# A change to a kernel

A Trainium2 kernel in raw Bass. Each change is traced through the code before it is run; then its result is given, and at the end why.

## The inputs

The reference program's inputs, by name, type and shape:

~~~text
x: float32 [8, 256, 256]
ctx_1024: float32 [8, 77, 256]
fside_BxS2_0: float32 [8, 77]
mask_BxS2_bk0: bool [8, 77]
g_xattn: float32 [4]
g_ffn: float32 [4]
L0_xattn_Wq: float32 [256, 256]
L0_xattn_bq: float32 [256]
L0_xattn_Wk: float32 [256, 256]
L0_xattn_bk: float32 [256]
L0_xattn_Wv: float32 [256, 256]
L0_xattn_bv: float32 [256]
L0_ffn_gate_w: float32 [8, 256]
L0_ffn_gate_bias: float32 [8]
L0_ffn_w1: float32 [8, 256, 256]
L0_ffn_w3: float32 [8, 256, 256]
L0_ffn_w2: float32 [8, 256, 256]
L0_ffn_sw1: float32 [512, 256]
L0_ffn_sw3: float32 [512, 256]
L0_ffn_sw2: float32 [256, 512]
L1_xattn_Wq: float32 [256, 256]
L1_xattn_Wk: float32 [256, 256]
L1_xattn_Wv: float32 [256, 256]
L1_xattn_Wo: float32 [256, 256]
L1_ffn_centroids: float32 [8, 256]
L1_ffn_ln_g: float32 [8, 256]
L1_ffn_ln_b: float32 [8, 256]
L1_ffn_w1: float32 [8, 256, 1024]
L1_ffn_b1: float32 [8, 1024]
L1_ffn_w2: float32 [8, 1024, 256]
L1_ffn_b2: float32 [8, 256]
L2_xattn_ln_x_g: float32 [256]
L2_xattn_ln_x_b: float32 [256]
L2_xattn_ln_l_g: float32 [256]
L2_xattn_ln_l_b: float32 [256]
L2_xattn_q_gamma: float32 [64]
L2_xattn_k_gamma: float32 [64]
L2_xattn_W_q: float32 [256, 256]
L2_xattn_W_kv: float32 [256, 512]
L2_xattn_W_out: float32 [256, 256]
L2_xattn_b_out: float32 [256]
L2_ffn_Ws1: float32 [256, 128]
L2_ffn_Ws2: float32 [128, 256]
L2_ffn_W1: float32 [8, 256, 128]
L2_ffn_W2: float32 [8, 128, 256]
L2_ffn_Wr: float32 [256, 8]
L3_xattn_Wq: float32 [256, 256]
L3_xattn_bq: float32 [256]
L3_xattn_Wkv: float32 [256, 512]
L3_xattn_bkv: float32 [512]
L3_xattn_Wp: float32 [256, 256]
L3_xattn_bp: float32 [256]
L3_ffn_Wg: float32 [256, 8]
L3_ffn_bg: float32 [8]
L3_ffn_We: float32 [8, 256, 256]
L3_ffn_be: float32 [8, 256]
~~~

## The kernel

This version passes the check below. Parts that the changes do not touch are left out, as marked.

~~~python
from contextlib import ExitStack
import concourse.bass as bass
import numpy as np
from concourse import mybir
F32 = mybir.dt.float32
BF16 = mybir.dt.bfloat16
I32 = mybir.dt.int32
U8 = mybir.dt.uint8
ALU = mybir.AluOpType
ACT = mybir.ActivationFunctionType
AX_X = mybir.AxisListType.X
P = 128
# ... lines 13 to 15 left out
TPB = SEQ // P
# ... lines 17 to 22 left out
def wait(eng, sem, value):
    if isinstance(value, int) and value <= 0:
        return
    eng.wait_ge(sem, value)
def wait_apart(eng, sem, value, passed):
    wait(eng, sem, value)
    eng.sem_inc(passed, 1)
def steps(eng, n, body):
    body(0)
    with eng.Fori(1, n - 1) as i:
# ... lines 33 to 36 left out
def batches(eng, body):
    body(0, 3)
    body(1, 3)
    with eng.Fori(2, BATCH - 3) as b:
# ... lines 41 to 43 left out
def each_batch(eng, body):
# ... lines 45 to 52 left out
class Chip:
    def __init__(self, nc, ctx):
# ... lines 55 to 62 left out
        self.bank = ctx.enter_context(nc.psum_tensor("bank", [P, 8, 512], F32))
        self.ctxT = sb("ctxT", [P, KD, CTX], F32)
        self.room = sb("room", [P, ROOM], F32)
        self.mask = sb("mask", [P, CTX], U8)
        self.logits = Logits(self)
# ... lines 68 to 73 left out
    def sb(self, name, shape, dt):
        return self.ctx.enter_context(self.nc.sbuf_tensor(name, shape, dt))
class Logits:
    def __init__(self, chip):
        self.chip, self.taken = chip, 0
        self.weights = chip.sb("gate_weights", [P, KD, EXPERTS], F32)
# ... lines 80 to 82 left out
    def tile(self, pe):
        t, self.taken = self.taken, self.taken + 1
        for k in range(KD):
            last = pe.matmul(self.out[:, t * EXPERTS:(t + 1) * EXPERTS], self.chip.xnT[:, k, t * P:(t + 1) * P],
                             self.weights[:, k, :], start=(k == 0), stop=(k == KD - 1))
# ... lines 88 to 97 left out
class Stage:
    def __init__(self, chip, name, ctx):
        self.chip, self.nc, self.name, self.ctx = chip, chip.nc, name, ctx
    def sb(self, name, shape, dt=F32):
        return self.ctx.enter_context(self.nc.sbuf_tensor(f"{self.name}_{name}", shape, dt))
# ... lines 103 to 106 left out
class LentStage(Stage):
# ... lines 108 to 110 left out
    def sb(self, name, shape, dt=F32):
        words = int(np.prod(shape[1:])) // (2 if dt == BF16 else 1)
        for n, area in enumerate(self.areas):
            at = self.used[n]
            if at + words <= area.shape[1]:
                self.used[n] += words
                room = area[0:shape[0], at:at + words]
                if dt != F32:
                    room = room.bitcast(dt)
                axes = ["a", "b", "c"][:len(shape) - 1]
                return room.rearrange(f"p ({' '.join(axes)}) -> p {' '.join(axes)}", **dict(zip(axes, shape[1:])))
# ... lines 122 to 164 left out
        self.chip, self.banks, self.depth = st.chip, banks, depth
# ... lines 166 to 183 left out
        before = t - self.depth + 1
# ... lines 185 to 213 left out
    def tensor(self, pe, t, u):
        pe.wait_ge(self.main.normed, t + 1)
        wait(pe, self.copied, t - len(self.banks) + 1)
        for k in range(KD):
            last = pe.transpose(self.banks[u % len(self.banks)][:, k * P:(k + 1) * P], self.xn[:, u, k * P:(k + 1) * P],
                                self.chip.ident[:, :])
        last.then_inc(self.transposed, 1)
# ... lines 221 to 225 left out
        bank = self.banks[u % len(self.banks)]
# ... lines 227 to 237 left out
        self.norm, self.per = norm, norm.depth // 2
# ... lines 239 to 241 left out
    def vector(self, dve, before=lambda g: None):
# ... lines 243 to 252 left out
    def tensor(self, pe, tiles=range(TILES)):
        for t in tiles:
            self.norm.tensor(pe, t, t % self.norm.depth)
# ... lines 256 to 258 left out
class Loads:
    def __init__(self, chip, name):
        self.chip, self.at, self.copies = chip, 0, []
        self.logits_at = 0, 0
        self.loaded = chip.nc.alloc_semaphore(name=f"{name}_loaded")
    def place(self, dram, *shape, parts=P):
        n = int(np.prod(shape))
        room = self.chip.room[0:parts, self.at:self.at + n]
        self.at += n
        assert self.at <= ROOM
        if len(shape) == 2:
            room = room.rearrange("p (k n) -> p k n", k=shape[0])
        if dram is not None:
            self.copy(room, dram)
        return room
    def copy(self, room, dram):
        self.copies.append((room, dram))
    def weights(self, dram):
        return self.place(load_rows(dram), KD, dram.shape[1])
    def sync(self, sp):
        for room, dram in self.copies:
            sp.dma_start(room, dram).then_inc(self.loaded, 16)
# ... lines 281 to 290 left out
    def start(self):
        self.chip.finished.append(self.loaded)
        self.chip.logits.place(*self.logits_at)
        return len(self.copies)
class Clearing:
    def __init__(self, st, scratch, strips, part=0, parts=1):
        slots = scratch.rows.rearrange("(p r) d -> p (r d)", p=P)
        size = slots.shape[1] // parts
        self.slots = slots[:, part * size:(part + 1) * size]
# ... lines 300 to 304 left out
    def sync(self, sp, n):
        sp.wait_ge(self.zeros_ready, 1)
        sp.dma_start(self.slots[:, span(n, self.width)], self.zeros[:, :]).then_inc(self.cleared, 16)
# ... lines 308 to 315 left out
        norm = NextNorm(st, [chip.bank[:, n, :] for n in (6, 7)], depth=8)
# ... lines 317 to 366 left out
class ContextOfOneHead(Loads):
    HALF = CTX // 2
    def __init__(self, chip, a, ctx):
        super().__init__(chip, "l0x")
        pre = "L0_xattn_"
        self.w = {n: self.weights(a[pre + n]) for n in ("Wk", "Wv", "Wq")}
        self.bias = {n: self.place(a[pre + n], KD) for n in ("bq", "bk")}
        self.bv = self.place(a[pre + "bv"].partition_broadcast(KEYS), DIM, parts=KEYS)
        self.copy(chip.logits.weights[:, :, :], load_rows(a["L0_ffn_gate_w"]))
# ... lines 376 to 381 left out
    def ready(self, eng):
        eng.wait_ge(self.loaded, 16 * len(self.copies))
# ... lines 384 to 409 left out
def single_head_attention(chip, given, feed):
    nc = chip.nc
    with ExitStack() as ctx:
        st = Stage(chip, "l0x", ctx)
        bank = chip.bank
# ... lines 415 to 418 left out
        norm = NextNorm(st, [bank[:, 7, :]], keep=chip.keep)
# ... lines 420 to 440 left out
        def _(sp):
            def chunk(i, u):
                feed.sync(sp, i, u)
                clearing.sync(sp, 2 * i + u)
            pairs(sp, feed.chunks, chunk)
            clearing.finish(sp)
        @block.tensor
        def _(pe):
# ... lines 449 to 470 left out
            def batch(b, ahead):
# ... lines 472 to 479 left out
                else:
                    chip.logits.some(pe, 4, norm)
# ... lines 482 to 495 left out
            for u in range(TPB):
                chip.logits.some(pe, 4, norm)
# ... lines 498 to 577 left out
class HeadsAhead(Loads):
    HALF = CTX // 2
    def __init__(self, chip, a, layer):
# ... lines 581 to 585 left out
        self.w = {n: self.weights(a[pre + n]) for n in ("Wk", "Wv", "Wq", "Wo")}
        marks = self.place(a["row_marks"], 9)
        self.parity, self.part_rows, self.bias_marks = marks[:, 0:2], marks[:, 2:6], marks[:, 6:9]
        if self.key_bias:
            self.bias = self.place(a["key_bias"].partition_broadcast(P), CTX)
            self.bias_columns = self.place(a["key_bias_columns"], BATCH, parts=KEYS)
        else:
            self.bq, self.bk = self.place(a[pre + "bq"], KD), self.place(a[pre + "bk"], KD)
            self.bv = self.place(a[pre + "bv"].partition_broadcast(KEYS), DIM, parts=KEYS)
            self.bo = self.place(a[pre + "bp"].partition_broadcast(P), DIM)
        self.copy(chip.logits.weights[:, :, :], load_rows(a["L1_ffn_centroids" if layer == 1 else "L3_ffn_Wg"]))
# ... lines 597 to 616 left out
    def place_values(self, room):
        self.values = room
        self.v_pairs = room.rearrange("p (g r n) -> p g r n", r=2, n=2 * HEAD)
# ... lines 620 to 658 left out
    def tensor_queries(self, pe, norm, batches=range(1)):
# ... lines 660 to 707 left out
class RowNorm:
    def __init__(self, st, bank, keep_again=None, share=None):
        self.chip, self.bank, self.keep_again, self.share = st.chip, bank, keep_again, share
# ... lines 711 to 740 left out
    def gpsimd(self, pool, b):
# ... lines 742 to 744 left out
        widths, rstd, negated, offset = (room[:, at, :] for room in (self.widths, self.rstd, self.negated, self.offset))
# ... lines 746 to 763 left out
        parts = 1
        pool.tensor_tensor(negated[:, :, 0:kinds], rstd, self.signs[:, 0:1].unsqueeze(1).to_broadcast(shape),
                           ALU.mult).then_inc(self.negated_ready, 1)
        if kinds == 2:
            parts = 2
            pool.tensor_tensor(negated[:, :, 2:3], rstd[:, :, 0:1], self.signs[:, 2:3].unsqueeze(1).to_broadcast([P, TPB, 1]),
                               ALU.mult).then_inc(self.negated_ready, 1)
        pool.wait_ge(self.negated_ready, parts * b + parts)
# ... lines 772 to 781 left out
        act.activation(nth(self.keep_again, t), nth(self.chip.x, t), ACT.Identity, scale=self.column(self.rstd, t, 1),
                       bias=self.column(self.offset, t, 1)).then_inc(self.kept, 1)
# ... lines 784 to 786 left out
        act.activation(nth(self.chip.x, t), nth(self.chip.x, t), ACT.Identity, scale=self.column(self.whole, t, 0),
                       bias=self.column(self.offset, t, 2)).then_inc(self.shared, 1)
# ... lines 789 to 797 left out
    def tensor(self, pe, t):
        pe.wait_ge(self.applied, t + 1)
        wait(pe, self.copied, t)
        for k in range(KD):
            last = pe.transpose(self.bank[:, k * P:(k + 1) * P], self.xn[:, self.slot(t), k * P:(k + 1) * P],
                                self.chip.ident[:, :])
        last.then_inc(self.transposed, 1)
# ... lines 805 to 808 left out
def multi_head_attention(chip, given, layer, gate, norm_args, feed, store=None, areas=()):
    nc = chip.nc
    key_bias = given.key_bias
    with ExitStack() as ctx:
        st = LentStage(chip, f"l{layer}x", ctx, areas)
        bank = chip.bank
# ... lines 815 to 820 left out
        norm = RowNorm(st, n_bank, **norm_args(st))
# ... lines 822 to 828 left out
        parts = st.sb("max_parts", [P, TPB, P], BF16)
# ... lines 830 to 873 left out
        def _(pe):
            def project_q(b, parts=range(KD)):
# ... lines 876 to 879 left out
                for m in parts:
# ... lines 881 to 903 left out
            def turn_max(b):
                pe.wait_ge(parts_ready, b + 1)
                wait(pe, norm.copied, TPB * (b - 3))
                for u in range(TPB):
                    last = pe.matmul(m_bank[:, u * P:(u + 1) * P], parts[:, u, :], ident[:, :], start=True, stop=True)
# ... lines 909 to 950 left out
            def logits(n, turned):
                pe.wait_ge(norm.copied, turned)
                for _ in range(n):
                    chip.logits.tile(pe)
# ... lines 955 to 976 left out
                shift(b, 0)
                if b == 0:
                    fill(b, 0)
                else:
                    attend(b - 1, 1)
                for u in range(TPB):
                    find(b + 1, u)
                    if b < 2:
                        fill(b, 1 + u)
                    else:
                        if b >= 3:
                            norm.tensor(pe, TPB * (b - 3) + u)
                        project_out(b - 2, u)
                shift(b, 1)
                turn_max(b + 1)
                attend(b, 0)
                if b == 1:
                    project_q(6 if key_bias else 7)
                if b == 2 and key_bias:
                    project_q(7)
            shift(last_b, 0)
            attend(last_b - 1, 1)
            shift(last_b, 1)
            t = TPB * (last_b - 3)
            for u in range(TPB):
                norm.tensor(pe, t + u)
                project_out(last_b - 2, u)
            attend(last_b, 0)
            attend(last_b, 1)
            for u in range(TPB):
                project_out(last_b - 1, u)
            logits(3, t + TPB)
            for u in range(TPB):
                norm.tensor(pe, t + TPB + u)
# ... lines 1011 to 1019 stand in the diff
        def _(act):
            def copy_q(b):
                act.wait_ge(q_projected, b - first_q + 1)
                if key_bias:
                    act.activation(qT[:, :, span(b, SEQ)], q_bank.rearrange("p (m n) -> p m n", m=KD), ACT.Copy).then_inc(q_ready, 1)
                else:
                    for m in range(KD):
                        last = act.activation(qT[:, m, span(b, SEQ)], q_bank[:, m * SEQ:(m + 1) * SEQ], ACT.Identity,
                                              bias=bq[:, m:m + 1])
                    last.then_inc(q_ready, 1)
            def exponents(b, c):
                act.wait_ge(shifted, KD * b + c + 1)
                wait(act, attended, KD * (b - 1) + c + 1)
                act.activation(probsT[:, c, :].rearrange("p (j n) -> p j n", j=QUARTERS), s_banks[0:KEYS, :, :],
                               ACT.Exp, scale=HEAD ** -0.5,
                               bias=given.bias_columns[:, b:b + 1] if key_bias else 0.0).then_inc(probs_ready, 1)
            def keep_and_share(b):
                if key_bias:
                    for t in range(TPB * b, TPB * b + TPB):
                        norm.scalar_keep(act, t)
                        norm.scalar_share(act, t)
            if not key_bias:
                copy_q(1)
            for b in range(last_b):
                exponents(b, 0)
                if b == 0 and not key_bias:
                    copy_q(2)
                    copy_q(3)
                if b >= 3:
                    for u in range(TPB):
                        norm.scalar_apply(act, TPB * (b - 3) + u)
                if b == 1:
                    copy_q(4 if key_bias else 5)
                feed.high(act, b, 0)
                if b == 1:
                    copy_q(5 if key_bias else 6)
                elif b == 0 and not key_bias:
# ... lines 1057 to 1166 left out
        def _(pool):
# ... lines 1168 to 1174 left out
            def split_max(b):
                pool.wait_ge(max_ready, TPB * b + TPB)
                wait(pool, parts_turned, b)
                places = parts[:, :, :].rearrange("p u (j s) -> p (u j) s", j=QUARTERS)[:, :, 0:4 * PARTS_OF_MAX].rearrange(
# ... lines 1179 to 1185 left out
            pool.memset(parts[:, :, :], 0.0).then_inc(parts_cleared, 1)
# ... lines 1187 to 1212 left out
V_SLOTS = 4
KEYS_BEHIND = 3
def latent_loads(chip, a):
    loads = Loads(chip, "l2x")
    pre = "L2_xattn_"
    loads.context = loads.place(a["context"].rearrange("(b k) d -> k b d", b=BATCH), BATCH, DIM, parts=KEYS)
    loads.context_g, loads.context_b = loads.place(a[pre + "ln_x_g"], KD), loads.place(a[pre + "ln_x_b"], KD)
    loads.b_out = loads.place(a[pre + "b_out"].partition_broadcast(P), DIM)
    loads.w_kv, loads.w_q, loads.w_out = (loads.weights(a[pre + n]) for n in ("W_kv", "W_q", "W_out"))
# ... lines 1222 to 1226 left out
    loads.copy(chip.logits.weights[:, :, :], load_rows(a["L2_ffn_Wr"]))
    return loads
def latent_attention(chip, given):
    nc = chip.nc
    gate, both = 2, 2 * DIM
    with ExitStack() as ctx:
        st = Stage(chip, "l2x", ctx)
        bank = chip.bank
# ... lines 1235 to 1237 left out
        norm = NextNorm(st, [n_bank])
# ... lines 1239 to 1294 left out
        def _(pe):
# ... lines 1296 to 1375 left out
            def attend(b, m):
# ... lines 1377 to 1380 left out
                for k in range(1 + TPB):
                    for n, at in enumerate(halves):
                        h = 2 * m + n
                        if k == 0:
                            values, weights = c_v[:, b, h * L2_HEAD:(h + 1) * L2_HEAD], probsT[0:KEYS, h, 0, :]
                        else:
                            col = (k - 1) * DIM + h * L2_HEAD
                            values, weights = v[:, b % V_SLOTS, col:col + L2_HEAD], probsT[:, h, k, :]
                        last = pe.matmul(o_bank[at, m * SEQ:(m + 1) * SEQ], values, weights,
# ... lines 1390 to 1415 left out
            def scores_or_logits(b, i, ahead):
                if ahead >= 1:
                    scores(b + 1, i)
                else:
                    pe.wait_ge(probs_ready, SH * BATCH)
                    chip.logits.some(pe, 2, norm)
# ... lines 1422 to 1457 left out
            chip.logits.some(pe, 1, norm)
            norm.tensor(pe, TILES - 2 * TPB + 1, 1)
            project_out(BATCH - 1, 0)
            chip.logits.some(pe, 1, norm)
            project_out(BATCH - 1, 1)
            chip.logits.some(pe, 3, norm)
# ... lines 1464 to 1466 left out
        def _(act):
# ... lines 1468 to 1563 left out
            def batch(b, ahead):
                first, second = is_step(b, 0), is_step(b, 1)
                copy_probsT(b, 0)
                if not first:
# ... lines 1568 to 1570 left out
                if not (first or second):
                    norm.scalar(act, TPB * b - 2 * TPB, 0)
                for u in range(TPB):
# ... lines 1574 to 1577 left out
                    if u == 1 and not (first or second):
# ... lines 1579 to 1796 left out
class Chain:
    def __init__(self, eng, sem):
        self.eng, self.sem, self.count = eng, sem, 0
    def __call__(self, instruction):
        self.count += 1
        instruction.then_inc(self.sem, 1)
        self.eng.wait_ge(self.sem, self.count)
class Feed:
    def __init__(self, st, dram, high, low, chunk, name="", smalls=None):
        self.dram, self.high_part, self.low_part, self.chunk, self.smalls = dram, high, low, chunk, smalls
        self.chunks = dram.shape[1] // chunk
        self.staging = st.sb(f"{name}staging", [P, 2, chunk])
# ... lines 1809 to 1811 left out
    def sync(self, sp, i, u):
        c = 2 * i + u
        wait(sp, self.low_ready, c - 1)
        sp.dma_start(self.staging[:, u, :], self.dram[:, span(c, self.chunk)]).then_inc(self.loaded[u], 16)
    def sync_all(self, sp, between=lambda i: None):
# ... lines 1817 to 1823 left out
    def high(self, act, i, u):
        c = 2 * i + u
        act.wait_ge(self.loaded[u], 16 * i + 16)
        act.activation(self.high_part[:, span(c, self.chunk)], self.staging[:, u, :],
                       ACT.Copy).then_inc(self.high_ready, 1)
    def low(self, eng, i, u):
        c = 2 * i + u
        eng.wait_ge(self.high_ready, c + 1)
        eng.tensor_tensor(self.low_part[:, span(c, self.chunk)], self.staging[:, u, :],
                          self.high_part[:, span(c, self.chunk)], ALU.subtract).then_inc(self.low_ready, 1)
def pairs(eng, n, body):
# ... lines 1835 to 1837 left out
    steps(eng, n // 2, pair)
# ... lines 1839 to 1849 left out
def relu_square_experts(chip, a, ahead):
    nc = chip.nc
    gate = 4 + 2
    with ExitStack() as ctx:
        st = Stage(chip, "l2f", ctx)
        bank = chip.bank
        norm = NextNorm(st, [bank[:, n, :] for n in (6, 7)], depth=8)
# ... lines 1857 to 1859 left out
        logits, rest, work = (sb(n, [P, TILES, EXPERTS]) for n in ("logits", "rest", "work"))
        first, prob = sb("first", [P, TILES, EXPERTS]), sb("prob", [P, TILES, EXPERTS])
# ... lines 1862 to 1877 left out
        def if_routed(eng, body):
            eng.wait_ge(count_ready, 1)
            n = eng.value_load(count[0:1, 0:1])
            with eng.If(n != 0):
                body()
        with nc.Block() as block:
# ... lines 1884 to 1899 left out
            def _(pe):
                chip.logits.rest(pe, logits_ready)
# ... lines 1902 to 1973 left out
            def _(dve):
# ... lines 1975 to 1978 left out
                chain(dve.tensor_copy(logits[:, :, :], chip.logits.out.rearrange(
                    "p (t e) -> p t e", t=TILES)))
                pick_largest(dve, chain, logits, order, first, work, column)
                chain(dve.tensor_reduce(top[:, :], logits[:, :, :], AX_X, ALU.max))
                chain(dve.scalar_tensor_tensor(out=rest[:, :, :], in0=first[:, :, :], scalar=-HIDE, in1=logits[:, :, :],
# ... lines 1984 to 1992 left out
                chain(dve.tensor_tensor(prob[:, :, :], first[:, :, :], wide(second), ALU.mult))
# ... lines 1994 to 2042 left out
def linear_experts(chip, a, high, low, smalls, out):
    nc = chip.nc
    gate = 4 + 3
    with ExitStack() as ctx:
        st = Stage(chip, "l3f", ctx)
        bank = chip.bank
# ... lines 2049 to 2053 left out
        first, second = (sb(n, [P, TILES, EXPERTS]) for n in ("first", "second"))
# ... lines 2055 to 2080 left out
        def _(pe):
            chip.logits.rest(pe, logits_ready)
# ... lines 2083 to 2149 left out
        def _(dve):
# ... lines 2151 to 2156 left out
            chain(dve.tensor_tensor(gates[:, :, :], chip.logits.out.rearrange(
# ... lines 2158 to 2165 left out
            pick_largest(dve, chain, gates, order, first, work, column)
            chain(dve.scalar_tensor_tensor(out=rest[:, :, :], in0=first[:, :, :], scalar=-HIDE, in1=gates[:, :, :],
                                           op0=ALU.mult, op1=ALU.add))
            pick_largest(dve, chain, rest, order, second, work, column)
            chain(dve.tensor_tensor(first[:, :, :], first[:, :, :], second[:, :, :], ALU.add))
            chain(dve.tensor_tensor(gates[:, :, :], gates[:, :, :], first[:, :, :], ALU.mult))
# ... lines 2172 to 2218 left out
class Scratch:
    def __init__(self, nc, name, rows, results):
        self.rows = nc.dram_tensor(f"{name}_rows", [rows, DIM], F32, kind="Internal").ap()
# ... lines 2222 to 2240 left out
        self.earlier, self.ones = sb("earlier", [P, P], BF16), sb("ones", [P, P], BF16)
        self.starts = sb("starts", [P, TILES])
        self.before = sb("before", [P, EXPERTS, EXPERTS])
# ... lines 2244 to 2266 left out
    def tensor(self, pe, rank_bank, count_bank):
        pe.wait_ge(self.chosen_ready, 1)
        every = self.chosen[:, :, :].rearrange("p t e -> p (t e)")
        width = TILES * EXPERTS
        pe.matmul(rank_bank[:, 0:width], self.earlier[:, :], every, start=True, stop=False)
        for s in range(1, TILES):
            pe.matmul(rank_bank[:, s * EXPERTS:width], self.ones[:, :], every[:, 0:width - s * EXPERTS],
                      start=False, stop=(s == TILES - 1))
        pe.matmul(count_bank[:, 0:EXPERTS], self.ones[:, :], self.sum_parts[:, :], start=True,
                  stop=True).then_inc(self.ranked, 1)
# ... lines 2277 to 2323 left out
class SlotTokens:
    def __init__(self, st, big, sort, scratch):
# ... lines 2326 to 2328 left out
        self.lanes, self.firsts, self.tile_rows, self.row, self.spare = (
# ... lines 2330 to 2361 left out
    def tensor(self, pe, bank):
        width = 3 * self.sort.tiles
        self.sums = bank[:, 0:width].rearrange("p (c n) -> p c n", c=3)
        for t in range(TILES):
            if t % (TILES // 2) == 0:
                pe.wait_ge(self.lows_ready, t // (TILES // 2) + 1)
            last = pe.matmul(bank[:, 0:width], self.lows[:, t, :], self.spread[:, t, :, :].rearrange("p c n -> p (c n)"),
                             start=(t == 0), stop=(t == TILES - 1))
        last.then_inc(self.summed, 1)
# ... lines 2371 to 2378 left out
    def vector_target(self, dve, chain, bank):
        n = self.sort.tiles
        chain(dve.tensor_tensor(self.place[:, :], bank[:, 2 * n:3 * n], self.spare, ALU.mult))
        chain(dve.tensor_tensor(self.token[:, :], self.token[:, :], self.spare, ALU.add))
# ... lines 2383 to 2391 left out
def expert_part(weights, e, at, width):
    return weights[:, bass.ds(e, 1), :].rearrange("p a n -> p (a n)")[:, at:at + width]
PARTS = 3
BLOCKS_EARLY = 5
class SharedExperts:
# ... lines 2397 to 2399 left out
    def __init__(self, st, weights, half_gate):
        self.chip, self.weights, self.half_gate = st.chip, weights, half_gate
        self.bank = st.chip.bank
# ... lines 2403 to 2411 left out
    def up(self, pe, n, s):
        width = self.WIDTH
        pe.wait_ge(self.x_low_ready, n + 1)
        for c in range(self.CHUNKS):
            wait(pe, self.hidden_ready, self.CHUNKS * (n - 1) + c + 1)
            for branch in range(2):
                i = 0
                for x, w in ((self.x_high, 0), (self.x_low, 0), (self.x_high, 1)):
                    for k in range(KD):
                        i += 1
                        at = k * 4 * DIM + branch * 2 * DIM + c * P
                        last = pe.matmul(self.bank[:, c, branch * width:(branch + 1) * width],
                                         self.weights[w][:, at:at + P], x[:, s, k, :],
                                         start=(i == 1), stop=(i == PARTS * KD))
            last.then_inc(self.h_ready, 1)
    def down(self, pe, n, s):
        pe.wait_ge(self.low_ready, self.CHUNKS * n + self.CHUNKS)
        for j in range(self.TILES_EACH):
            pe.wait_ge(self.out_free, self.TILES_EACH * n + j + 1)
            i = 0
            for h, w in ((self.hidden_high, 0), (self.hidden_low, 0), (self.hidden_high, 1)):
                for c in range(self.CHUNKS):
                    i += 1
                    at = 8 * DIM + c * DIM
                    last = pe.matmul(self.bank[:, 4 + j, 0:DIM], h[:, s, c, j * P:(j + 1) * P],
                                     self.weights[w][:, at:at + DIM], start=(i == 1), stop=(i == PARTS * self.CHUNKS))
# ... lines 2438 to 2480 left out
    def pairs(self, eng, n, body):
        with eng.Fori(0, n) as i:
            for s in (1, 0):
                body(2 * i + 2 - s, s)
def silu_experts(chip, a, weights, ahead):
    nc = chip.nc
    gate = 4 + 0
    with ExitStack() as ctx:
        st = Stage(chip, "l0f", ctx)
        bank = chip.bank
# ... lines 2491 to 2493 left out
        split = weights[:, :, 0:experts_width].rearrange("p w (e n) -> p w e n", e=EXPERTS)
# ... lines 2495 to 2503 left out
        shared = SharedExperts(st, [weights[:, n, experts_width:] for n in range(2)], half_gate)
# ... lines 2505 to 2507 left out
        with nc.Block() as block:
# ... lines 2509 to 2517 left out
            def _(pe):
                chip.logits.rest(pe, logits_ready)
# ... lines 2520 to 2540 left out
            def _(dve):
# ... lines 2542 to 2548 left out
                logits = chip.logits.out.rearrange("p (t e) -> p t e", t=TILES)
                chain(dve.tensor_reduce(column[:, :], logits, AX_X, ALU.max))
                chain(dve.tensor_tensor(scores[:, :, :], logits, wide(column), ALU.subtract))
# ... lines 2552 to 2583 left out
        with ExitStack() as inner:
            st3 = LentStage(chip, "l0r", inner, [chip.room])
# ... lines 2586 to 2599 left out
            def _(pe):
                def up(i, q):
# ... lines 2602 to 2605 left out
                    for m in range(4):
                        s = 0
                        for x, w in ((lanes.high, 0), (lanes.low, 0), (lanes.high, 1)):
                            for k in range(KD):
                                s += 1
                                at = k * 2 * DIM + m * P
                                last = pe.matmul(bank[:, u, m * P:(m + 1) * P], placed.parts[w][:, q, at:at + P],
# ... lines 2613 to 2658 left out
class PlacedWeights:
    def __init__(self, st, split, width, slots, room=None):
        self.split, self.width, self.slots = split, width, slots
        self.room = room or st.sb("placed", [P, slots, 2, width], BF16)
        self.parts = [self.room[:, :, n, :] for n in range(2)]
        self.copied = [st.sem(f"placed{q}") for q in range(slots)]
    def copy(self, sp, lanes, i, q, e, released):
        slot = q % self.slots
        wait(sp, released, lanes.AHEAD * i + q - self.slots + 1)
        sp.dma_start(self.room[:, slot, :, :],
                     self.split[:, :, bass.ds(e, 1), 0:self.width].rearrange("p w a n -> p w (a n)")).then_inc(
            self.copied[slot], 16)
    def ready(self, pe, i, q):
        rounds = SlotLanes.AHEAD // self.slots
        pe.wait_ge(self.copied[q % self.slots], 16 * (rounds * i + q // self.slots) + 16)
class TileConstants:
# ... lines 2675 to 2686 left out
    def ready(self, eng, i, q):
        eng.wait_ge(self.loaded[q], 32 * i + 32)
class SlotLanes:
    AHEAD = 4
    def __init__(self, st, scratch, turn_bank, n, expert_of, packed_of, room=None, constants=None, behind=1):
        self.chip, self.scratch, self.turn_bank, self.n, self.behind = st.chip, scratch, turn_bank, n, behind
# ... lines 2693 to 2695 left out
        if room is None:
            room = sb("room", [P, 2 * self.AHEAD, DIM])
        self.rows, self.y = room[:, 0:self.AHEAD, :], room[:, self.AHEAD:2 * self.AHEAD, :]
# ... lines 2699 to 2713 left out
    def expert(self, eng, j):
        at = self.expert_of[0:1, j:j + 1] if isinstance(j, int) else self.expert_of[0:1, bass.ds(j, 1)]
        return eng.value_load(at, min_val=0, max_val=EXPERTS - 1)
# ... lines 2717 to 2722 left out
    def sync(self, sp, placed, released):
# ... lines 2724 to 2733 left out
        for q in range(self.AHEAD):
            load(0, q)
            if q < placed.slots:
                bring(0, q)
        def step(i):
            if placed.slots == self.AHEAD:
# ... lines 2740 to 2746 left out
            for q in range(self.AHEAD):
                if q in self.lanes_of(i + 1):
                    load(i + 1, q)
                next_i, next_q = i + (q + placed.slots) // self.AHEAD, (q + placed.slots) % self.AHEAD
# ... lines 2751 to 2769 left out
    def tensor_loop(self, pe, up, down):
# ... lines 2771 to 2779 left out
        def step(i):
            first = self.behind if is_step(i, 0) else 0
            here = self.lanes_of(i)
            for q in here:
# ... lines 2784 to 2788 left out
                if q >= first:
# ... lines 2790 to 2798 left out
    def y_stored(self, eng, i, q):
        wait(eng, self.stored[q], 16 * i)
    def quads(self, eng, split, body, finish):
# ... lines 2802 to 2811 left out
        steps(eng, self.groups, step)
# ... lines 2813 to 2851 left out
class TokenLanes(SlotLanes):
# ... lines 2853 to 2855 left out
    def sync(self, sp, placed, released, weights_ready, constants_free):
        first = [self.expert(sp, q) for q in range(placed.slots)]
        constants_free(sp)
        for q, e in enumerate(first):
            self.constants.load(sp, self, 0, q, e)
        sp.wait_ge(weights_ready, 1)
        for q, e in enumerate(first):
            placed.copy(sp, self, 0, q, e, released)
        def step(i):
            for q in range(self.AHEAD):
                next_i, next_q = i + (q + placed.slots) // self.AHEAD, (q + placed.slots) % self.AHEAD
# ... lines 2867 to 2901 left out
def combine(chip, name, ahead, sort, scratch, weight, norm_args, shared=None, left=(), areas=()):
# ... lines 2903 to 2906 left out
        norm = NextNorm(st, [chip.bank[:, n, :] for n in (6, 7)], depth=2 * per, **norm_args)
# ... lines 2908 to 2985 left out
                    norm.tensor(pe, t, u)
                if g < 2 and heads:
                    ahead.tensor_queries(pe, norm, range(2 * g, 2 * g + 2))
        @block.scalar
        def _(act):
            for n in left:
                if n + 1 in left:
                    shared.high_x(act, n + 1, (n + 1) % 2)
                shared.scalar(act, n, n % 2)
            if heads:
                ahead.scalar_keys(act)
            for g in range(groups):
                for t, u in buffers(g):
                    norm.scalar(act, t, u)
                if g < 2 and heads:
                    ahead.scalar_queries(act, range(2 * g, 2 * g + 2))
def relu_experts(chip, a, weights, split_before, ahead):
    nc = chip.nc
    gate = 4 + 1
    with ExitStack() as ctx:
        st = Stage(chip, "l1f", ctx)
        bank = chip.bank
        sb, sem = st.sb, st.sem
        scratch = chip.scratch[1]
        hidden_width = (a["L1_ffn_columns"].shape[2] - 2 * KD) * P
        chunks = hidden_width // P
        per_expert = KD * hidden_width + chunks * DIM
        sort = Sorting(st, 1)
        order = sb("order", [P, EXPERTS])
        columns = sb("columns", [P, EXPERTS, 2 * KD + chunks])
        latent_g, latent_b = sb("ln_l_g", [P, KD]), sb("ln_l_b", [P, KD])
        nearness, work, mask = (sb(n, [P, TILES, EXPERTS]) for n in ("nearness", "work", "mask"))
        weight, column = sb("weight", [P, TILES]), sb("column", [P, TILES])
        high, low = (weights[:, n, :] for n in range(2))
        split = weights[:, :, :].rearrange("p w (e n) -> p w e n", e=EXPERTS)
# ... lines 3021 to 3047 stand in the diff
            tokens = SlotTokens(st, LentStage(chip, "l1s", inner, [spare_rows]), sort, scratch)
            n = sort.tiles
            hidden_high, hidden_low = (st2.sb(nm, [P, 2, hidden_width], BF16) for nm in ("hidden_high", "hidden_low"))
            lane_tiles = hidden_width // DIM
            lanes = TokenLanes(st2, scratch, bank[:, 7, :], n, sort.expert_of, sort.packed_of, chip.keep[:, 2 * lane_tiles:, :],
                               TileConstants(st2, columns, a["L1_ffn_b2"]), tokens=tokens)
            hidden = [chip.keep[:, u * lane_tiles:(u + 1) * lane_tiles, :].rearrange("p a n -> p (a n)") for u in range(2)]
            places = chip.xnT[:, :, :].rearrange("p k n -> p (k n)").bitcast(BF16).rearrange(
                "p (s w n) -> p s w n", w=2, s=2)
            placed = PlacedWeights(st2, split, KD * hidden_width, 2, places)
            h_banks = hidden_width // 512
            h_bank = [bank[:, 4 * u:4 * u + h_banks, :].rearrange("p a n -> p (a n)") for u in range(2)]
            rank_bank, count_bank, token_bank = bank[:, 1, :], bank[:, 2, :], bank[:, 3, :]
            h_ready, biased, high_ready, low_ready = (st2.sem(nm) for nm in (
                "h_ready", "biased", "high_ready", "low_ready"))
            block = inner.enter_context(nc.Block())
# ... lines 3064 to 3075 stand in the diff
                    sp.dma_start(rows[:, :], a[f"L2_xattn_{w}"]).then_inc(columns_loaded, 16)
                for c in range(slots, pieces):
                    load_weights(sp, c)
                sp.wait_ge(columns_loaded, 16 * 3)
                sp.wait_ge(experts_ready, 1)
# ... lines 3081 to 3090 stand in the diff
            def _(pe):
                def up(i, q):
                    j, u = lanes.AHEAD * i + q, q % 2
                    placed.ready(pe, i, q)
                    pe.wait_ge(lanes.low_ready, j + 1)
                    wait(pe, biased, j - 1)
                    for m in range(chunks):
                        s = 0
                        for x, w in ((lanes.high, 0), (lanes.low, 0), (lanes.high, 1)):
                            for k in range(KD):
                                s += 1
                                at = k * hidden_width + m * P
                                last = pe.matmul(h_bank[u][:, m * P:(m + 1) * P], placed.parts[w][:, u, at:at + P],
                                                 x[:, u, k, :], start=(s == 1), stop=(s == PARTS * KD))
                    last.then_inc(h_ready, 1)
                def down(i, q, e):
                    j, u = lanes.AHEAD * i + q, q % 2
                    pe.wait_ge(low_ready, j + 1)
                    wait(pe, lanes.y_copied, j - 1)
                    s = 0
                    for h, w in ((hidden_high, 0), (hidden_low, 0), (hidden_high, 1)):
                        for c in range(chunks):
                            s += 1
                            last = pe.matmul(bank[:, 2 + u, 0:DIM], h[:, u, c * P:(c + 1) * P],
                                             expert_part(split[:, w, :, :], e, KD * hidden_width + c * DIM, DIM),
                                             start=(s == 1), stop=(s == PARTS * chunks))
                    last.then_inc(lanes.y_ready, 1)
                chip.logits.rest(pe, logits_ready)
                pe.wait_ge(loaded, 16)
                sort.tensor(pe, rank_bank, count_bank)
                tokens.tensor(pe, token_bank)
                pe.wait_ge(experts_ready, 1)
                lanes.tensor_loop(pe, up, down)
            @block.scalar
            def _(act):
                def step(i, q):
                    j, u = lanes.AHEAD * i + q, q % 2
                    act.wait_ge(biased, j + 1)
                    wait(act, lanes.y_ready, j - 1)
# ... lines 3130 to 3136 stand in the diff
            @block.vector
            def _(dve):
                def step(i, q):
                    j, u = lanes.AHEAD * i + q, q % 2
                    lanes.constants.ready(dve, i, q)
                    dve.wait_ge(h_ready, j + 1)
                    wait(dve, low_ready, j - 1)
                    dve.tensor_tensor(hidden[u].rearrange("p (c n) -> p c n", c=chunks),
                                      h_bank[u].rearrange("p (c n) -> p c n", c=chunks),
                                      lanes.constants.columns_now[:, q, 2 * KD:].unsqueeze(2).to_broadcast([P, chunks, P]),
                                      ALU.add).then_inc(biased, 1)
                    dve.wait_ge(high_ready, j + 1)
                    dve.scalar_tensor_tensor(out=hidden_low[:, u, :], in0=hidden[u], scalar=0.0, in1=hidden_high[:, u, :],
                                             op0=ALU.max, op1=ALU.subtract).then_inc(low_ready, 1)
                chain = Chain(dve, chained)
                dve.wait_ge(loaded, 16)
                dve.wait_ge(logits_ready, 1)
                chain(dve.tensor_copy(nearness[:, :, :], chip.logits.out.rearrange(
                    "p (t e) -> p t e", t=TILES)))
                chain(dve.tensor_reduce(weight[:, :], nearness[:, :, :], AX_X, ALU.max))
                dve.sem_inc(tanh_wanted, 1)
                pick_largest(dve, chain, nearness, order, mask, work, column)
                sort.vector_slots(dve, chain, [mask], rank_bank, count_bank)
                tokens.vector_spread(dve, chain)
# ... lines 3161 to 3170 stand in the diff
                chain(dve.tensor_scalar(weight[:, :], weight[:, :], 0.5, 0.5, ALU.mult, ALU.add))
                chain(dve.tensor_scalar(weight[:, :], weight[:, :], chip.gate[:, gate:gate + 1], None, ALU.mult))
                lanes.vector_loop(dve, step, bank)
        combine(chip, "l1c", ahead, sort, scratch, [weight], {"affine": (latent_g, latent_b)},
                areas=[weights[:, 0, :].bitcast(F32)])
def layer0(chip, a, given, ahead):
    with ExitStack() as ctx:
        st = Stage(chip, "l0", ctx)
        width = a["L0_ffn_weights"].shape[1]
        weights = st.sb("weights", [P, 2, width], BF16)
        with ExitStack() as inner:
            feed = Feed(Stage(chip, "l0w", inner), a["L0_ffn_weights"], weights[:, 0, :], weights[:, 1, :],
                        width // TILES)
            single_head_attention(chip, given, feed)
        silu_experts(chip, a, weights, ahead)
def layer1(chip, a, given, ahead):
    with ExitStack() as ctx:
        st = Stage(chip, "l1", ctx)
        width = a["L1_ffn_weights"].shape[1]
        weights = st.sb("weights", [P, 2, width], BF16)
        part = 4 * width // EXPERTS
        with ExitStack() as inner:
            lent = [weights[:, n, part:].bitcast(F32) for n in range(2)]
            staging = 2 * part // TILES
            feed = Feed(LentStage(chip, "l1w", inner, [lent[0][:, 0:staging]]), a["L1_ffn_weights"][:, 0:part], weights[:, 0, 0:part],
                        weights[:, 1, 0:part], part // TILES)
            multi_head_attention(chip, given, 1, 1, lambda st: {"keep_again": chip.keep, "share": chip.gate[:, 5:6]},
                                 feed, chip.scratch[1], [lent[0][:, staging:], lent[1]])
        chip.release()
        chip.finished.append(chip.scratch[1].rows_stored)
        relu_experts(chip, a, weights, part, ahead)
def layer2(chip, a, given, ahead):
    latent_attention(chip, given)
    chip.release()
    relu_square_experts(chip, a, ahead)
# ... lines 3206 to 3224 left out
def program(nc, a, out):
    with ExitStack() as ctx:
        chip = Chip(nc, ctx)
        chip.out = out
        chip.scratch = [Scratch(nc, "l0", slot_tiles(2) * P, slot_tiles(2) * P), TokenScratch(nc, "l1", 1)]
        first = ctx.enter_context(ExitStack())
        given = attention_loads(chip, a, 0, first)
        begin(chip, a, given)
        for n in range(len(LAYERS)):
            ahead = attention_loads(chip, a, n + 1, first)
            LAYERS[n](chip, a, given, ahead)
            chip.release()
            first.close()
# ... lines 3238 to 3316 left out
~~~

## The check

Each version is built for the chip and then run in the instruction-level simulator with its race detector on. The run must end, and the outputs must be finite and agree with the reference within bounds. A version can fail by a data race, a semaphore race, a deadlock, NaN or inf, wrong values, a read of memory that it has not written, or a refusal by the build. The simulator fills memory that was never written with NaN and refuses most reads of bytes that still belong to an earlier tile.

## Change 1, to the kernel above

~~~diff
--- before.py
+++ after.py
@@ -1011,9 +1011,10 @@
             for u in range(TPB):
                 project_out(last_b, u)
             logits(5, t + 2 * TPB)
-            for u in range(TPB):
-                norm.tensor(pe, t + 2 * TPB + u)
-            logits(4, t + 3 * TPB)
+            norm.tensor(pe, t + 2 * TPB)
+            logits(1, t + 2 * TPB + 1)
+            norm.tensor(pe, t + 2 * TPB + 1)
+            logits(2, t + 3 * TPB)
             for u in range(TPB):
                 norm.tensor(pe, t + 3 * TPB + u)
         @block.scalar
@@ -3021,27 +3022,38 @@
         loaded, logits_ready, chained = sem("loaded"), sem("logits_ready"), sem("chained")
         tanh_wanted, tanh_ready = sem("tanh_wanted"), sem("tanh_ready")
         columns_loaded = sem("columns_loaded")
-        chunk, slots, in_room = 1024, 8, 4
+        chunk, slots, in_room, in_parts = 1024, 12, 4, 4
         first = split_before // chunk
         pieces = EXPERTS * per_expert // chunk - first
         spare = chip.xnT[:, :, :].rearrange("p k n -> p (k n)")
-        staging = [span_of[:, n * chunk:(n + 1) * chunk] for span_of, many in ((chip.room, in_room), (spare, slots - in_room))
+        late = slots - in_parts, pieces - slots
+        parts = [weights[:, w, (first + slots) * chunk:].bitcast(F32) for w in range(2)]
+        staging = [span_of[:, n * chunk:(n + 1) * chunk] for span_of, many in (
+            (chip.room, in_room), (spare, slots - in_room - in_parts), (parts[0], in_parts // 2), (parts[1], in_parts // 2))
                    for n in range(many)]
+        high_order = [*range(in_room), *range(late[0], slots), *range(in_room, late[0]), *range(slots, pieces)]
+        def rounds(q):
+            return len(range(q, pieces, slots))
+        def parts_free(eng):
+            for q in range(late[0], slots):
+                eng.wait_ge(w_split[q], 1)
         w_loaded, w_split = [sem(f"w_loaded{q}") for q in range(slots)], [sem(f"w_split{q}") for q in range(slots)]
         w_high_ready, weights_ready, experts_ready = sem("w_high_ready"), sem("weights_ready"), sem("experts_ready")
         def load_weights(sp, c):
             wait(sp, w_split[c % slots], c // slots)
             sp.dma_start(staging[c % slots], a["L1_ffn_weights"][:, span(first + c, chunk)]).then_inc(w_loaded[c % slots], 16)
         def high_part(act, c):
+            if c == slots:
+                parts_free(act)
             act.wait_ge(w_loaded[c % slots], 16 * (c // slots) + 16)
             act.activation(high[:, span(first + c, chunk)], staging[c % slots], ACT.Copy).then_inc(w_high_ready, 1)
         def low_part(eng, c):
-            eng.wait_ge(w_high_ready, c + 1)
+            eng.wait_ge(w_high_ready, high_order.index(c) + 1)
             eng.tensor_tensor(low[:, span(first + c, chunk)], staging[c % slots], high[:, span(first + c, chunk)],
                               ALU.subtract).then_inc(w_split[c % slots], 1)
         def room_split(eng):
             for q in range(in_room):
-                eng.wait_ge(w_split[q], pieces // slots)
+                eng.wait_ge(w_split[q], rounds(q))
         with ExitStack() as inner:
             st2 = LentStage(chip, "l1r", inner, [chip.room])
             spare_rows = chip.keep[:, 0:TILES // 2, :].rearrange("p t d -> p (t d)")
@@ -3064,12 +3076,13 @@
             @block.sync
             def _(sp):
                 sp.dma_start(order[:, :], a["order"].partition_broadcast(P)).then_inc(loaded, 16)
-                for c in range(in_room):
-                    load_weights(sp, c)
+                load_weights(sp, 0)
                 sort.sync(sp, a)
                 tokens.sync(sp, a)
+                for c in (*range(1, in_room), *range(slots - in_parts, slots)):
+                    load_weights(sp, c)
                 sp.wait_ge(logits_ready, 1)
-                for c in range(in_room, slots):
+                for c in range(in_room, slots - in_parts):
                     load_weights(sp, c)
                 sp.dma_start(columns[:, :, :], a["L1_ffn_columns"]).then_inc(columns_loaded, 16)
                 for rows, w in ((latent_g, "ln_l_g"), (latent_b, "ln_l_b")):
@@ -3081,10 +3094,8 @@
                 lanes.sync(sp, placed, h_ready, weights_ready, room_split)
             @block.gpsimd
             def _(pool):
-                for c in range(1, slots, 2):
-                    low_part(pool, c)
                 lanes.gpsimd_first(pool)
-                for c in range(slots + 1, pieces, 2):
+                for c in (11, 3, 7, 15):
                     low_part(pool, c)
                 lanes.gpsimd_loop(pool)
             @block.tensor
@@ -3130,7 +3141,7 @@
                     act.activation(hidden_high[:, u, :], hidden[u], ACT.Relu).then_inc(high_ready, 1)
                 act.wait_ge(tanh_wanted, 1)
                 act.activation(weight[:, :], weight[:, :], ACT.Tanh, scale=0.5).then_inc(tanh_ready, 1)
-                for c in range(pieces):
+                for c in high_order:
                     high_part(act, c)
                 room_split(act)
                 lanes.scalar_loop(act, step, bank, h_ready)
@@ -3161,10 +3172,10 @@
                 sort.vector_experts(dve, chain)
                 dve.sem_inc(experts_ready, 1)
                 tokens.vector_source(dve, chain, token_bank)
-                for c in range(0, pieces, 2):
+                for c in (0, 1, 2, 8, 9, 10, 4, 5, 6, 12, 13, 14):
                     low_part(dve, c)
                 for q in range(slots):
-                    dve.wait_ge(w_split[q], pieces // slots)
+                    dve.wait_ge(w_split[q], rounds(q))
                 dve.sem_inc(weights_ready, 1)
                 tokens.vector_target(dve, chain, token_bank)
                 dve.wait_ge(tanh_ready, 1)
~~~

### Trace

1. The diff, hunk by hunk.
   - `multi_head_attention`, PE tail: `logits(4, t + 3 * TPB)` after two transposes becomes transpose, `logits(1, t + 2 * TPB + 1)`, transpose, `logits(2, t + 3 * TPB)`.
   - `relu_experts` setup: `slots` 8 to 12. Four new staging slots lie in the tail of `weights`. `high_order`, `rounds` and `parts_free` are new. `high_part`, `low_part` and `room_split` are reworked.
   - SP: pieces 1 to 3 and slots 8 to 11 are loaded after `tokens.sync`; slots 4 to 7 after `logits_ready`.
   - Pool: no pieces before `gpsimd_first`; then 11, 3, 7, 15.
   - ACT: order `high_order`.
   - DVE: a fixed list of twelve pieces, and waits on `rounds(q)`.

2. Logits. `pe.wait_ge(norm.copied, turned)` guards each call. Taking `TPB` = 2 and `last_b` = 7, `t` = 8. The calls are `logits(3, 10)` for tiles 0-2, `logits(5, 12)` for 3-7, then `norm.tensor(12)`, `logits(1, 13)` for tile 8, `norm.tensor(13)`, `logits(2, 14)` for tiles 9 and 10, and transposes 14 and 15. Each tile index is below the copied count. Can `logits(1, 13)` block for ever? It needs the copy of tile 12, whose transpose was issued just before it and needs only `applied` and `copied` 12. No printed line makes the copier wait on logits. Eleven tiles are done instead of twelve; `chip.logits.rest` in the next block continues from `taken`. Its body is left out, but `tile` counts `taken` itself, so no tile is repeated.
   Each tile's matmuls form a complete `start`/`stop` group in its own columns. Clearing bits for the next group leaves finished data, as the Trainium skill says of `first_mm` (PSUM page). This hunk closes.

3. Sizes. The fixed lists cover 0 to 15, so `pieces` must be 16. `split_before` is `4 * width // EXPERTS`. With eight experts and `hidden_width` 1024, `per_expert` is 2·1024 + 8·256 = 4096, `width` is 32768, `first` is 16 and `pieces` is 16. The surrounding code agrees: `lane_tiles` = 4, `hidden` takes keep tiles 0-7, the lane room takes tiles 8-15, and `h_bank` takes banks 0-1 and 4-5. DVE has 0,1,2,8,9,10,4,5,6,12,13,14 and Pool 11,3,7,15: each piece exactly once.
   `parts[w]` starts at bf16 column 28·1024 and has 4096 bf16, or 2048 fp32: two chunks. Slots 0-3 are room, 4-7 `spare` (`xnT`, 4096 words), 8-9 the high tail, 10-11 the low tail. `high_order` is 0,1,2,3,8,9,10,11,4,5,6,7,12,13,14,15.

4. Do pieces 12 to 15 destroy staged data? `high` of 12 and 13 falls on slot 8, of 14 and 15 on slot 9; `low` of 12 and 13 falls on slot 10, of 14 and 15 on slot 11. Before piece 12, ACT runs `parts_free`, waiting for `w_split[8]` to `w_split[11]` at 1. Each comes from `low_part`, the last reader of its slot, and that reader had waited for ACT's own read. The ACT writes are ordered.
   The low writes on DVE and Pool wait `high_order.index(c) + 1`: 13 for piece 12, 16 for piece 15. ACT reaches 13 only after `parts_free`, so Pool's read of slot 11 precedes DVE's writes by that chain as well. Earlier pieces write chunks 0 to 11, outside the tail.

5. Second rounds. Pieces 12 to 15 use slots 0 to 3 with `wait(sp, w_split[c % slots], 1)`. Piece 15 waits for piece 3, split by Pool after 11. The load waits are 16, then 32. Are increments of one semaphore mixed? `w_split[3]` gets 3 and 15 from Pool; `w_split[0..2]` get both from DVE. Each load is issued only after the previous split, so no wait can be met by another DMA. `rounds(q)` is 2 for q = 0 to 3 and 1 otherwise, matching the increments; `pieces // slots` would have been 1. `room_split` waits for 2 on all four room slots.

6. Deadlock. SP issues 0, then 1-3 and 8-11, waits `logits_ready`, issues 4-7, the columns, then 12-15. ACT needs 0-3, 8-11, 4-7 in that order. DVE handles 0,1,2, 8,9,10 with thresholds 1,2,3,5,6,7, then 4,5,6 at 9,10,11. Pool handles 11 at 8, 3 at 4, 7 at 12, 15 at 16. ACT at piece 12 needs 8-11 split, all available from high counts at most 8. Piece 12's load needs split 0. No cycle.
   Could `tokens.sync` now block loads 1-3 on something behind the splits? The DVE sorting and token work up to `vector_source` precedes every `low_part`, and PE work precedes the lanes. Could `gpsimd_first` wait for a later split? The old Pool had pieces 9, 11, 13 and 15 after it too, and DVE's `weights_ready` needs those, so it could not depend on `weights_ready` then either.

7. Pool loses its four early pieces, and with them the wait for `w_high_ready` 8 before `gpsimd_first`. Does that call use memory those waits protected? Its body is left out. The lane room given is `chip.keep` tiles 8-15, which no staging slot touches, and the `st2` room was still being restaged during the old call. Nothing printed shows a dependence.

8. The first write of the tail slots. Attention borrowed `lent[0]` and `lent[1]`, the tail included. The new DMA writes come after that block and `chip.release()`. `rows_stored` is appended only after that release, so could a row store still read a lent area? `keep_again` gives `chip.keep` as the destination of the normalised rows, a plausible source for the store; the storing line is left out. No printed line puts its source in the tail, so this stays a residual doubt.

9. `xnT` slots. Loads 4 to 7 follow `logits_ready`, hence PE's last logits read. `placed.copy` writes `places` over them only after `weights_ready`, which follows every `w_split` count. `down` reads `weights` after `placed.ready`, so through the same chain.

10. Operands: the fp32 bitcast of a bf16 tail starts at an even offset, element-aligned as the Trainium skill asks on its SBUF page. ACT and DVE read SBUF only here, and Pool touches no PSUM. Eight more semaphores are allocated; the total cannot be formed from printed lines.

11. Weighing. The riskiest new access is the staging of slots 8 to 11 inside the tail that pieces 12 to 15 later fill; `parts_free(act)` and the `high_order.index(c) + 1` wait close it. Counts, rounds and logits indices agree. The remaining doubts rest on omitted bodies (`gpsimd_first`, the row store). The forecast is that it passes.

Verdict before the run: it passes the check (chance of passing: 80 in 100).

### Result

The version passed the check. It also gave the right result on a Trainium2 chip.

## Why change 1 passed

A near version failed with a data race:

~~~text
PsumBankConflict: PSUM bank conflict (core 0): Activation READ(bank) and the earlier PE WRITE(bank) both use PSUM bank 7, partitions 0-31, and nothing orders them: the earlier instruction is PE instruction #3022 and engine Activation is only synchronized with PE instructions through #3020.
Prior Instruction I-7674 :  PE Matmult out=[dt.float32@bank_set+3904:[[4096, 128], [1, 8]]] in=[dt.float32@gate_weights_set+8:[[16, 128], [1, 8]], dt.float32@xnT_set+3072:[[4096, 128], [1, 128]]] start_tensor_calc=False stop_tensor_calc=True tile_size=(128, 128) tile_position=(0, 0) 
[cut]
~~~

From that version to this one:

~~~diff
--- before.py
+++ after.py
@@ -1013,10 +1013,9 @@
             logits(5, t + 2 * TPB)
             norm.tensor(pe, t + 2 * TPB)
-            logits(1, t + 2 * TPB)
+            logits(1, t + 2 * TPB + 1)
             norm.tensor(pe, t + 2 * TPB + 1)
-            logits(1, t + 2 * TPB)
+            logits(2, t + 3 * TPB)
             for u in range(TPB):
                 norm.tensor(pe, t + 3 * TPB + u)
-                logits(1, t + 3 * TPB)
         @block.scalar
         def _(act):
~~~

The easiest place to break is the attention tail, where a single logits tile now sits between transposes 12 and 13. The message puts logits in PSUM bank 7, partitions 0-31, where ACT also reads. That read is the copy of the transpose just made: the repair gives this write one more `norm.copied` to wait for.

The reported write is `bank_set+3904`, with `xnT_set+3072` as an operand: tile 8, second `k` (2048 + 8·128). It is the first tile after `norm.tensor(pe, t + 2 * TPB)`.

With `t` = 8, the near version called `logits(1, t + 2 * TPB)` there. Its wait is `norm.copied` at 12, a count the transpose of tile 12 had already required. The matmul could therefore start while tile 12 was still being copied out. ACT was ordered with PE only through #3020, before matmul #3022.

This version passes `t + 2 * TPB + 1`, so `pe.wait_ge(norm.copied, turned)` waits for 13, the copy of tile 12. `logits(2, t + 3 * TPB)` waits for 14 after transpose 13, and no logits call in this block follows the last two transposes.

The rule, that two engines may not use one bank and quadrant unordered, comes from the message and the Trainium skill's PSUM page. In the kernel before the change, `logits(4, t + 3 * TPB)` waited for both copies.

The trace in hindsight. The forecast was right. Step 2 decided it: it named the `norm.copied` guard and found the right waits, 13 and 14. It tested that guard for deadlock, tile repetition and `has_written`, though, and not for the bank that ACT reads, so the central risk was closed only in passing. Step 11 likewise ranked the staging in the `weights` tail as riskiest.

The sixteen pieces, the rounds of 2 and 1, the thresholds 13 and 16 and the eleven tiles all recount.

Steps 2, 6, 7 and 8 rested partly on left-out bodies: the copier, `tokens.sync`, `gpsimd_first` and the row store. The simulator run settles those doubts for the checker, and the chip run gave the right result.

To carry over. When matmuls are moved between transposes that an engine copies out of PSUM, and the matmuls write the same bank and quadrant as the transposes, check that the wait before each matmul counts the copy of the transpose issued just before it, not the one before that.
